# A change to a kernel

A Trainium2 kernel in raw Bass. Each change is traced through the code before it is run; then its result is given, and at the end why.

## The inputs

From the reference program:

~~~python
kernel_name = 'mk_adaln_d1_jaxref_r8_2fb08e'
~~~

The reference program's inputs, by name, type and shape:

~~~text
L0_attn_x: float32 [8, 1024, 128]
L0_attn_enc_q: float32 [8, 128, 16]
L0_attn_enc_v: float32 [8, 128, 16]
L0_attn_metric_w1: float32 [128, 64]
L0_attn_metric_b1: float32 [64]
L0_attn_metric_w2: float32 [64, 128]
L0_attn_metric_b2: float32 [128]
L0_attn_base_metric: float32 [8, 16]
L0_attn_hebb_U: float32 [8, 16, 4]
L0_attn_hebb_V: float32 [8, 4, 16]
L0_attn_decoder: float32 [128, 128]
L0_ffn_Wr: float32 [8, 128]
L0_ffn_A: float32 [8, 64, 128]
L0_ffn_Bw: float32 [8, 128, 64]
L0_c: float32 [8, 128]
L0_wmod: float32 [128, 768]
~~~

## The kernel

This version passes the check below. Parts that the changes do not touch are left out, as marked.

~~~python
from contextlib import ExitStack
import numpy as np
import concourse.bass as bass
from concourse import mybir
ALU = mybir.AluOpType
ACT = mybir.ActivationFunctionType
F32 = mybir.dt.float32
BF16 = mybir.dt.bfloat16
AX_X = mybir.AxisListType.X
P = 128
NB, T, D = 8, 1024, 128
NH, HD = 8, 16
WIN, TOPK = 64, 32
RANK = 4
NE, ER = 8, 64
NR, NG = 4, 2
TP = T + WIN
CH = P
NCH = NB * T // CH
CPB = T // CH
HALF = 512
VD = HD + 1
BIG = 1e30
GONE = -1e4
EPS_LN = 1e-5
GATE2 = 0.2 * 0.2
C_ID = 0
C_MASK = C_ID + P
C_UNF = C_MASK + 3 * NG * WIN
C_ROW = C_UNF + 2 * WIN
C_SELN = C_ROW + 3
C_SELQ = C_SELN + NG * NH
C_BLK = C_SELQ + NR * HD
C_EXP = C_BLK + NG * NR
C_END = C_EXP + NE * ER
def constants():
    c = np.zeros((P, C_END), np.float32)
    c[:, C_ID:C_ID + P] = np.eye(P, dtype=np.float32)
    i = (np.arange(P) % WIN)[:, None]
    late = (np.arange(P) >= WIN)[:, None]
    j = np.arange(WIN)[None, :]
    own = np.where(j > i, BIG, np.where(j == i, -BIG, 0.0))
    before = np.where(j > i, 0.0, BIG)
    none = np.zeros_like(own)
    first, middle, last = np.where(late, none, before), np.where(late, before, own), np.where(late, own, none)
    c[:, C_MASK:C_MASK + 3 * NG * WIN] = np.concatenate([first, first, middle, middle, last, last], 1)
    c[:, C_UNF:C_UNF + 2 * WIN] = np.concatenate([np.where(late, middle, first), np.where(late, last, middle)], 1) <= 0
    e = np.arange(P) % 32
    r = np.arange(P) // 32
    c[:, C_ROW] = np.where(e < HD, -2.0, 0.0)
    c[:, C_ROW + 1] = e == HD + 1
    c[:, C_ROW + 2] = (e == HD) | (e == HD + 1)
    for p in range(P):
        if e[p] < HD:
            for g in range(NG):
                c[p, C_SELN + g * NH + NG * r[p] + g] = -0.5
            c[p, C_SELQ + r[p] * HD + e[p]] = 1.0
    for h in range(NH):
        c[h * RANK:(h + 1) * RANK, C_BLK + (h % NG) * NR + h // NG] = 1.0
    for x in range(NE):
        c[x, C_EXP + x * ER:C_EXP + (x + 1) * ER] = 1.0
    return c
def adaln_block(nc, x, encq, encv, w1, b1, w2, b2, base, hebu, hebv, dec, wr, amat, bmat, cin, wmod, consts, out):
    ctx = ExitStack()
    def sb(name, shape, dt=F32):
        return ctx.enter_context(nc.sbuf_tensor(name, shape, dt))
    def sem(name):
        return ctx.enter_context(nc.semaphore(name))
    with ctx:
        con = sb("con", [P, C_END])
        encq_sb = sb("encq_sb", [P, NG, P])
        encv_sb = sb("encv_sb", [P, P])
# ... lines 73 to 78 left out
        hebv_sb = sb("hebv_sb", [NH * RANK, HD])
# ... lines 80 to 87 left out
        seln = con[:, C_SELN:C_SELN + NG * NH].rearrange("p (g h) -> p g h", g=NG)
        unf = con[:, C_UNF:C_UNF + 2 * WIN].rearrange("p (v j) -> p v j", v=2)
        ident_bf = sb("ident_bf", [P, P], BF16)
        mask_bf = sb("mask_bf", [P, 3 * NG * WIN], BF16)
        bias = sb("bias", [P, 4])
        hT_all = sb("hT_all", [P, NB * TP])
        qT_all = sb("qT_all", [P, NG, NB * TP])
        dec_b = sb("dec_b", [P, NB, D])
        g_b = sb("g_b", [P, NB, D])
        selheb = sb("selheb", [P, NG, 2, NR * HD])
        aS = sb("aS", [P, NG, NB])
# ... lines 99 to 105 left out
        udiag = sb("udiag", [NH * RANK, NG, NR, 32])
        vdiag = sb("vdiag", [NH * RANK, NG, NR, HD])
        key = sb("key", [P, 2, NH * WIN])
# ... lines 109 to 125 left out
        gate_er = sb("gate_er", [P, 4, NB])
        bsc = big[:].rearrange("p a s (b d) -> p (a s) b d", b=NB)
        hst = sb("hst", [P, 2, 3 * WIN])
        tst = sb("tst", [P, 2, NG, CH])
        sst = sb("sst", [P, 2, NG, 3 * WIN])
        sqs = sb("sqs", [P, 2, NG, 3 * WIN])
        nst = sb("nst", [NH, 2, 3 * WIN])
        work = sb("work", [P, 2, NH * WIN])
        m8 = sb("m8", [P, NH, 8])
        wun = big[:, 0].rearrange("p s (h j) -> p s h j", h=NH)
        wts = big[:, 1].rearrange("p s (h t) -> p s h t", h=NH)
        vst = sb("vst", [P, 4, NH, 2, VD])
        qh = sb("qh", [P, 4, NG, 2, NR * HD])
        cst = sb("cst", [P, 2, NH, VD])
        den = sb("den", [P, 2, NH])
        rden = sb("rden", [P, 2, NH])
        qsq = sb("qsq", [P, NH * HD])
# ... lines 143 to 147 left out
        hsc = sb("hsc", [P, NH])
        t1 = sb("t1", [P, NH * HD])
        t2 = sb("t2", [P, NH * HD])
        osp = sb("osp", [P, 2, NH * HD])
# ... lines 152 to 161 left out
        psD = ctx.enter_context(nc.psum_tensor("psD", [P, 4, 512], F32))
        psW = ctx.enter_context(nc.psum_tensor("psW", [P, 2, 512], F32))
        psC = ctx.enter_context(nc.psum_tensor("psC", [P, 512], F32))
        psX = ctx.enter_context(nc.psum_tensor("psX", [P, 512], F32))
        pD = psD[:, :, 0:3 * P].rearrange("p r (b x) -> p r b x", b=3)
        pV = psD[:, 0:2, 3 * P:4 * P]
        pQH = psD[:, 2:4, 3 * P:4 * P]
        pC = psC[:, 0:NH * 2 * VD]
        pO = psX[:, 2 * P:3 * P]
        pAtt = psX[:, 3 * P:4 * P]
        pN2 = psX[:, 0:P]
        pY = psX[:, P:2 * P]
        pN = psW[0:NH, 0, 0:3 * WIN]
# ... lines 175 to 179 left out
        bf_set = sem("bf_set")
# ... lines 181 to 193 left out
        selheb_ready = sem("selheb_ready")
# ... lines 195 to 201 left out
        hT_ready = sem("hT_ready")
        pq_ready = sem("pq_ready")
        q_ready = sem("q_ready")
        qsum8_ready = sem("qsum8_ready")
        pads_ready = sem("pads_ready")
# ... lines 207 to 223 left out
        ones_set = sem("ones_set")
        waits_alone = sem("waits_alone")
        opnd_ready = sem("opnd_ready")
        s_ready = sem("s_ready")
        pn_ready = sem("pn_ready")
        nst_ready = sem("nst_ready")
        rows_in = [sem("rows_in0"), sem("rows_in1")]
        dist_ready = sem("dist_ready")
        outer_ready = sem("outer_ready")
        d2_ready = sem("d2_ready")
# ... lines 234 to 236 left out
        qhs_ready = sem("qhs_ready")
# ... lines 238 to 242 left out
        wts_ready = sem("wts_ready")
# ... lines 244 to 252 left out
        mix_step = sem("mix_step")
# ... lines 254 to 269 left out
        def need(eng, s, value):
            if isinstance(value, int) and value <= 0:
                return
            eng.wait_ge(s, value)
        def wait_alone(eng, s, value):
            if isinstance(value, int) and value <= 0:
                return
            eng.wait_ge(s, value)
            if not isinstance(value, int):
                eng.sem_inc(waits_alone, 1)
        FIRST, LAST = -3, NCH + 2
        LOOP0, LOOP1, UNROLL = 5, 58, 4
        def steps(eng, step, routing=None):
            for i in range(FIRST, LOOP0):
                if routing and i <= 1:
                    routing(i)
                step(i, i % UNROLL)
            with eng.Fori(LOOP0, LOOP1, UNROLL) as i0:
                for u in range(UNROLL):
                    step(i0 + u, (LOOP0 + u) % UNROLL)
            for i in range(LOOP1 + UNROLL - 1, LAST + 1):
                step(i, i % UNROLL)
        def there(i, off):
            return not isinstance(i, int) or 0 <= i + off < NCH
        def column(k):
            return k * CH + (k // CPB) * WIN
        block = ctx.enter_context(nc.Block())
        @block.sync
        def _(sync):
            xh = x.rearrange("(n c p) d -> p n c d", c=4, p=P)
            for n in range(2):
                sync.dma_start(xp[:, n], xh[:, n]).then_inc(xp_in[n], 16)
            sync.dma_start(c_sb[:], cin).then_inc(c_in, 16)
            sync.dma_start(wmod_sb[:], wmod).then_inc(c_in, 16)
            sync.dma_start(con[:], consts).then_inc(con_in, 16)
            sync.dma_start(encq_sb[:], encq).then_inc(wq_in, 16)
            for dst, src in ((encv_sb, encv), (w1_sb, w1), (b1_sb, b1), (w2_sb, w2), (b2_sb, b2), (base_sb, base),
                             (hebu_sb, hebu), (hebv_sb, hebv), (dec_sb, dec), (wr_sb, wr), (a_sb, amat), (b_sb, bmat)):
                sync.dma_start(dst[:], src).then_inc(wts_in, 16)
            sync.dma_start(x0_sb[:], x.rearrange("(b t) d -> b t d", b=NB)[:, 0, :]).then_inc(wts_in, 16)
            for n in range(2, 4):
                sync.dma_start(xp[:, n], xh[:, n]).then_inc(xp_in[n], 16)
            with sync.Fori(4, 2 * NB - 3, 4) as n0:
                for u in range(4):
                    sync.wait_ge(xn_ready, n0 - 3 + u)
                    sync.dma_start(xp[:, u], xh[:, bass.ds(n0 + u, 1)].squeeze(1)).then_inc(xp_in[u], 16)
            xc = x.rearrange("(n p) d -> p n d", p=P)
            oc = out.rearrange("(n p) d -> p n d", p=P)
            def step(i, ph):
                k = i - 3
                if there(i, -3):
                    s = (ph - 3) % 2
                    sync.wait_ge(yo_ready, k + 1)
                    sync.dma_start(oc[:, bass.ds(k, 1)].squeeze(1), yo[:, s]).then_inc(out_in[s], 16)
                k, s = i + 3, (ph + 3) % 2
                if there(i, 3):
                    sync.wait_ge(nst_ready, k + 1)
                    for g in range(NG):
                        n_g = nst[g:NH:NG, s]
                        sync.dma_start(sst[HD:P:32, s, g, :], n_g).then_inc(rows_in[s], 16)
                        sync.dma_start(tst[HD + 1:P:32, s, g, :], nst[g:NH:NG, s, WIN:3 * WIN]).then_inc(rows_in[s], 16)
                k = i + 1
                if there(i, 1):
                    need(sync, att_ready, k - 3)
                    sync.dma_start(xs[:, (ph + 1) % 4], xc[:, bass.ds(k, 1)].squeeze(1)).then_inc(xs_in[(ph + 1) % 4], 16)
            steps(sync, step)
            for s in range(2):
                sync.wait_ge(out_in[s], 16 * NCH // 2)
        @block.gpsimd
        def _(pool):
            links = [0]
            def link(ins):
                links[0] += 1
                ins.then_inc(pool_chain, 1)
                pool.wait_ge(pool_chain, links[0])
            for col, value in enumerate((EPS_LN, 1e-8, 1.0, 0.0)):
                nc.gpsimd.memset(bias[:, col:col + 1], value).then_inc(bias_set, 1)
            nc.gpsimd.memset(udiag[:], 0.0).then_inc(ones_set, 1)
            for s in range(4):
                nc.gpsimd.memset(vst[:, s, :, :, HD:VD], 1.0).then_inc(ones_set, 1)
            pool.wait_ge(con_in, 16)
            nc.gpsimd.tensor_copy(ident_bf[:], ident).then_inc(bf_set, 1)
            nc.gpsimd.tensor_copy(mask_bf[:], con[:, C_MASK:C_MASK + 3 * NG * WIN]).then_inc(bf_set, 1)
            pool.wait_ge(wts_in, 16 * 13)
            pool.wait_ge(ones_set, 1)
            hk = NH * RANK
            for g in range(NG):
# ... lines 357 to 371 left out
            def step(i, ph):
                k, s, s4 = i - 2, ph % 2, (ph - 2) % 4
                if there(i, -2):
                    q, hb = qh[:, s4, :, 0], qh[:, s4, :, 1]
                    g2, g3, h3 = "p (g x) -> p g x", "p (g r e) -> p g r e", "p (h e) -> p h e"
                    pool.wait_ge(rnn_ready, k + 1)
                    nc.gpsimd.tensor_tensor(hsc[:], gat[:, s], rnn[:, s], ALU.mult).then_inc(mix_step, 1)
                    pool.wait_ge(mix_step, 4 * k + 1)
                    nc.gpsimd.tensor_tensor(t2[:].rearrange(g3, g=NG, r=NR), hb.rearrange("p g (r e) -> p g r e", r=NR),
                                            hsc[:].rearrange("p (g r) -> p g r", g=NG).unsqueeze(3)
                                            .broadcast_to([P, NG, NR, HD]), ALU.mult).then_inc(mix_step, 1)
                    pool.wait_ge(rden_ready, k + 1)
                    nc.gpsimd.tensor_tensor(t1[:].rearrange(h3, h=NH), cst[:, s, :, 0:HD],
                                            rden[:, s].unsqueeze(2).broadcast_to([P, NH, HD]), ALU.mult).then_inc(mix_step, 1)
                    pool.wait_ge(mix_step, 4 * k + 3)
                    nc.gpsimd.tensor_tensor(t1[:], t1[:], t2[:], ALU.add).then_inc(mix_step, 1)
                    pool.wait_ge(mix_step, 4 * k + 4)
                    need(pool, po_ready, k - 1)
                    nc.gpsimd.tensor_tensor(osp[:, s].rearrange(g2, g=NG), t1[:].rearrange(g2, g=NG), q,
                                            ALU.mult).then_inc(osp_ready, 1)
                k, s, s4 = i - 1, (ph - 1) % 2, (ph - 1) % 4
                if there(i, -1):
# ... lines 394 to 405 left out
                if there(i, 3):
                    b, c0 = k // CPB, column(k)
                    wait_alone(pool, dist_ready, k - 1)
                    win = qT_all[:, :, bass.ds(c0, 3 * WIN)]
                    nc.gpsimd.tensor_tensor(sst[:, s], win, aS[:, :, bass.ds(b, 1)].broadcast_to([P, NG, 3 * WIN]),
                                            ALU.mult).then_inc(s_ready, 1)
                    nc.gpsimd.tensor_copy(tst[:, s], qT_all[:, :, bass.ds(c0 + WIN, CH)]).then_inc(opnd_ready, 1)
                    nc.gpsimd.tensor_copy(hst[:, s], hT_all[:, bass.ds(c0, 3 * WIN)]).then_inc(opnd_ready, 1)
                    pool.wait_ge(s_ready, k + 1)
                    wait_alone(pool, pn_ready, k - 1)
                    nc.gpsimd.tensor_tensor(sqs[:, s], sst[:, s], win, ALU.mult).then_inc(opnd_ready, 1)
                k, s4 = i, ph % 4
                if there(i, 0):
                    pool.wait_ge(qhs_ready, k + 1)
                    need(pool, n2_ready, k)
                    nc.gpsimd.tensor_tensor(qsq[:].rearrange("p (g x) -> p g x", g=NG), qh[:, s4, :, 0], qh[:, s4, :, 0],
                                            ALU.mult).then_inc(qsq_ready, 1)
            def routing(i):
                if i == 1:
                    pool.wait_ge(gb_ready, 2)
            steps(pool, step, routing)
        @block.scalar
        def _(act):
# ... lines 429 to 444 left out
            def columns(n):
                return bass.ds((n // 2) * TP + WIN + (n % 2) * HALF, HALF)
# ... lines 447 to 471 left out
            act.wait_ge(pheb_ready, 2)
            for g in range(NG):
                nc.scalar.activation(selheb[:, g, 1], psX[:, 256 + g * 64:320 + g * 64], ACT.Copy).then_inc(selheb_ready, 1)
            act.wait_ge(pm1_ready, 1)
            nc.scalar.activation(h1[:], psX[0:64, 0:NB], ACT.Gelu, bias=b1_sb[:]).then_inc(h1_ready, 1)
            act.preload_act_table_set("natural_log_exp_and_others")
            act.wait_ge(p0_ready, 1)
# ... lines 479 to 490 left out
            def routing(i):
                if i == -3:
                    act.wait_ge(r0_dve, 4)
                    nc.scalar.activation(s8[:, 7, 0:1], s8[:, 6, 1:2], ACT.Ln, bias=bias[0:NB, 0:1]).then_inc(r0_act, 1)
                    act.wait_ge(r0_act, 5)
                    nc.scalar.activation(s8[:, 7, 1:2], s8[:, 7, 0:1], ACT.Exp, scale=-0.5).then_inc(r0_act, 1)
                if i == -2:
                    act.wait_ge(r0_dve, 7)
                    nc.scalar.activation(s8[:, 11], s8[:, 8], ACT.Exp, bias=s8[:, 10, 0:1]).then_inc(r0_act, 1)
            def step(i, ph):
# ... lines 501 to 507 left out
                if there(i, 1):
                    act.wait_ge(dist_ready, k + 1)
                    need(act, picked, 16 * (k - 2) + 4)
                    e = key[:, s].rearrange("p (r x) -> p r x", r=NR)
                    nc.scalar.activation(e[0:WIN], pD[0:WIN, :, 0], ACT.Relu).then_inc(outer_ready, 1)
                    nc.scalar.activation(e[WIN:P], pD[WIN:P, :, 2], ACT.Relu).then_inc(outer_ready, 1)
                if there(i, -2):
                    act.wait_ge(po_ready, i - 1)
                    nc.scalar.activation(oT[:, ph % 2], pO, ACT.Copy).then_inc(oT_ready, 1)
                if there(i, 1):
                    need(act, c_ready, k - 3)
                    nc.scalar.activation(vst[:, s4, :, :, 0:HD], pV.rearrange("p v (h e) -> p h v e", h=NH),
                                         ACT.Relu).then_inc(vst_ready, 1)
                    need(act, osp_ready, k - 3)
                    nc.scalar.activation(qh[:, s4].rearrange("p g a x -> p g (a x)"), pQH, ACT.Copy).then_inc(qhs_ready, 1)
                if there(i, -2):
                    act.wait_ge(att_ready, i - 1)
                    nc.scalar.activation(x2[:, ph % 2], pAtt, ACT.Copy).then_inc(x2_ready, 1)
                k, s = i - 3, (ph - 3) % 2
                if there(i, -3):
# ... lines 528 to 558 left out
                    nc.scalar.activation(lnn[:], n2g[:, s], ACT.Ln).then_inc(lnn_done, 1)
                    act.wait_ge(lnn_done, k + 1)
                    nc.scalar.activation(rnn[:, s], lnn[:], ACT.Exp, scale=-0.5).then_inc(rnn_ready, 1)
                k, s = i + 3, (ph + 3) % 2
                if there(i, 3):
                    act.wait_ge(pn_ready, k + 1)
                    need(act, rows_in[s], 64 * (k // 2))
                    nc.scalar.activation(nst[:, s], pN, ACT.Copy).then_inc(nst_ready, 1)
                k, s = i - 2, ph % 2
                if there(i, -2):
                    act.wait_ge(mvc_ready, k + 1)
                    nc.scalar.activation(lv_c[:], mv_c[:, s, 1:2], ACT.Ln, bias=bias[:, 0:1]).then_inc(lnc_done, 1)
                    act.wait_ge(lnc_done, k + 1)
                    nc.scalar.activation(rs_c[:, s:s + 1], lv_c[:], ACT.Exp, scale=-0.5).then_inc(rsc_ready, 1)
            steps(act, step, routing)
        @block.vector
        def _(dve):
            links = [0]
            def link(ins):
                links[0] += 1
                ins.then_inc(dve_chain, 1)
                dve.wait_ge(dve_chain, links[0])
# ... lines 581 to 699 left out
            def routing(i):
                if i == -1:
                    dve.wait_ge(r0_pe, 4)
                    lg = s8[:, 8]
                    link(v.tensor_copy(lg, psX[0:NB, 144:144 + NE]))
                    link(v.max(s8[:, 9], lg))
                    v.tensor_scalar(s8[:, 10, 0:1], s8[:, 9, 0:1], -1.0, None, ALU.mult).then_inc(r0_dve, 1)
                    link(v.tensor_scalar(s8[:, 12], lg, s8[:, 9, 1:2], None, ALU.is_gt))
                    link(v.tensor_scalar(s8[:, 13], lg, s8[:, 9, 1:2], None, ALU.is_equal))
                    link(v.tensor_copy(s8[:, 14], s8[:, 13]))
                    for sh in (1, 2, 4):
                        link(v.tensor_copy(s8[:, 15], s8[:, 14]))
                        link(v.tensor_tensor(s8[:, 14, sh:NE], s8[:, 14, sh:NE], s8[:, 15, 0:NE - sh], ALU.add))
                    link(v.tensor_reduce(s8[:, 16, 0:1], s8[:, 12], AX_X, ALU.add))
                    link(v.tensor_scalar(s8[:, 16, 1:2], s8[:, 16, 0:1], -1.0, 2.0, ALU.mult, ALU.add))
                    link(v.tensor_scalar(s8[:, 17], s8[:, 14], s8[:, 16, 1:2], None, ALU.is_le))
                    link(v.tensor_tensor(s8[:, 17], s8[:, 17], s8[:, 13], ALU.mult))
                    link(v.tensor_tensor(s8[:, 17], s8[:, 17], s8[:, 12], ALU.add))
                    dve.wait_ge(r0_act, 7)
                    link(v.tensor_tensor(s8[:, 18], s8[:, 11], s8[:, 17], ALU.mult))
                    link(v.tensor_reduce(s8[:, 19, 0:1], s8[:, 18], AX_X, ALU.add))
                    link(v.reciprocal(s8[:, 19, 1:2], s8[:, 19, 0:1]))
                    v.tensor_scalar(s8[:, 20], s8[:, 18], s8[:, 19, 1:2], None, ALU.mult).then_inc(r0_dve, 1)
                    dve.wait_ge(r0_pe, 5)
                    v.tensor_copy(gateT[:], psX[0:NE, 152:152 + NB]).then_inc(r0_dve, 1)
                    dve.wait_ge(r0_pe, 6)
                    link(v.tensor_copy(gate_er[:].rearrange("p k b -> p (k b)"), psX[:, 160:160 + 4 * NB]))
                if i == 0:
                    for kt in range(4):
                        v.tensor_tensor(bsc[:, kt], b_sb[:, kt].unsqueeze(1).broadcast_to([P, NB, D]),
                                        gate_er[:, kt].unsqueeze(2).broadcast_to([P, NB, D]), ALU.mult).then_inc(bsc_ready, 1)
                if i == 1:
                    for half, bank in enumerate((psC, psX)):
                        four = slice(4 * half, 4 * half + 4)
                        dve.wait_ge(pG_ready, half + 1)
                        link(v.tensor_tensor(mI[:], bank[:].rearrange("p (b d) -> p b d", b=4),
                                             ident.unsqueeze(1).broadcast_to([P, 4, D]), ALU.add))
                        v.tensor_tensor(g_b[:, four], g_b[:, four], mI[:], ALU.mult).then_inc(gb_ready, 1)
                        if half == 0:
                            dve.wait_ge(gb_ready, 1)
            def rounds(i, ph, rnd):
                s = ph % 2
                src = key[:, s] if rnd == 0 else work[:, s]
                for half in range(2):
                    wait_alone(dve, picked, 16 * i + 4 * (rnd - 1) + 3 + half)
                    for h in range(4 * half, 4 * half + 4):
                        last = v.max(m8[:, h], src[:, h * WIN:(h + 1) * WIN])
                    last.then_inc(picked, 1)
                for half in range(2):
                    wait_alone(dve, picked, 16 * i + 4 * rnd + 1 + half)
                    for h in range(4 * half, 4 * half + 4):
                        cols = slice(h * WIN, (h + 1) * WIN)
                        last = v.match_replace(work[:, s, cols], m8[:, h], src[:, cols], GONE)
                    last.then_inc(picked, 1)
            def step(i, ph):
                if there(i, 0):
                    dve.wait_ge(key_ready, i + 1)
                    wait_alone(dve, w_ready, i - 1)
                    rounds(i, ph, 0)
                k, s = i - 3, (ph - 3) % 2
                if there(i, -3):
                    dve.wait_ge(rsc_ready, k + 1)
                    need(dve, pn2_ready, k - 1)
                    v.tensor_scalar(n_c[:, s], x2[:, s], mv_c[:, s, 0:1], rs_c[:, s:s + 1], ALU.subtract,
                                    ALU.mult).then_inc(nc_ready, 1)
                k, s = i - 1, (ph - 1) % 2
                if there(i, -1):
                    dve.wait_ge(qsq_ready, k + 1)
                    need(dve, n2g_ready, 2 * (k - 1))
                    v.tensor_reduce(n2[:, s], qsq[:].rearrange("p (h e) -> p h e", h=NH), AX_X, ALU.add).then_inc(n2_ready, 1)
                if there(i, 0):
                    rounds(i, ph, 1)
                k, s = i + 1, (ph + 1) % 2
                if there(i, 1):
                    dve.wait_ge(qhs_ready, k + 1)
                    e = key[:, s].rearrange("p (r x) -> p r x", r=NR)
                    v.scalar_tensor_tensor(out=e, in0=pD[:, :, 1], scalar=0.0, in1=e, op0=ALU.max, op1=ALU.min).then_inc(d2_ready, 1)
                if there(i, 0):
                    rounds(i, ph, 2)
                k, s = i - 2, ph % 2
                if there(i, -2):
                    dve.wait_ge(x2_ready, k + 1)
                    v.bn_stats(st_c[:], x2[:, s]).then_inc(stc_ready, 1)
                    wait_alone(dve, stc_ready, k + 1)
                    v.bn_aggr(mv_c[:, s], st_c[:]).then_inc(mvc_ready, 1)
                if there(i, 0):
                    rounds(i, ph, 3)
                k, s = i - 1, (ph - 1) % 2
                if there(i, -1):
                    dve.wait_ge(cst_ready, 2 * (k + 1))
                    need(dve, rden_ready, k - 1)
                    v.tensor_scalar(den[:, s], cst[:, s, :, HD], 1e-8, None, ALU.add).then_inc(den_done, 1)
                    dve.wait_ge(den_done, k + 1)
                    v.reciprocal(rden[:, s], den[:, s]).then_inc(rden_ready, 1)
            steps(dve, step, routing)
        @block.tensor
        def _(pe):
# ... lines 797 to 804 left out
            pe.wait_ge(con_in, 16)
            pe.wait_ge(diag_ready, 2 * NG)
            for g in range(NG):
                mm(psX[:, 256 + g * 64:320 + g * 64], udiag[:, g].rearrange("k r e -> k (r e)"),
                   vdiag[:, g].rearrange("k r e -> k (r e)"), start=True, stop=True).then_inc(pheb_ready, 1)
            pe.wait_ge(wq_in, 16)
            pe.wait_ge(modn_ready, 2)
# ... lines 812 to 834 left out
            def gate_rows(pr):
                pe.wait_ge(gates_n_ready, 1)
                need(pe, gatew_ready, pr)
                for j in range(2):
                    last = mm(psC[:, j * 256:(j + 1) * 256], con[0:NB, 2 * pr + j:2 * pr + j + 1].broadcast_to([NB, P]),
                              gn[:].rearrange("b u d -> b (u d)"), start=True, stop=True)
                last.then_inc(pgate_ready, 1)
            gate_rows(0)
            pe.wait_ge(wts_in, 16 * 13)
            pe.wait_ge(sig_ready, 1)
            pe.wait_ge(selheb_ready, 2 * NG)
            for g in range(NG):
                last = mm(psX[0:64, 0:NB], w1_sb[:, g], sig[:, g], start=(g == 0), stop=(g == NG - 1))
            last.then_inc(pm1_ready, 1)
            pe.wait_ge(q_ready, 4 * NB)
            first = slice(WIN, NB * TP, TP)
            for g in range(NG):
                o = psW[0:NB, 1, 0:256].rearrange("p (a g x) -> p a g x", a=2, g=NG)[:, :, g]
                mm(o, qT_all[:, g, first], selheb[:, g], start=True, stop=True)
            mm(psW[0:NB, 1, 256:384], hT_all[:, first], encv_sb[:], start=True, stop=True).then_inc(p0_ready, 1)
            pe.wait_ge(h1_ready, 1)
            for g in range(NG):
# ... lines 857 to 866 left out
            pe.wait_ge(r0_dve, 5)
            nc.tensor.transpose(psX[:, 136:136 + NB], z8[:, 8], con[0:NB, 0:NB]).then_inc(r0_pe, 1)
            pe.wait_ge(bf_set, 2)
            def routing(i):
                if i == -2:
                    pe.wait_ge(r0_dve, 6)
                    mm(psX[0:NB, 144:144 + NE], h0T[:], wr_sb[:], start=True, stop=True).then_inc(r0_pe, 1)
                    pe.wait_ge(r0_dve, 8)
                    nc.tensor.transpose(psX[0:NE, 152:152 + NB], s8[:, 20], con[0:NB, 0:NB]).then_inc(r0_pe, 1)
                    pe.wait_ge(r0_dve, 9)
                    for kt in range(4):
                        last = mm(psX[:, 160 + kt * NB:160 + (kt + 1) * NB], con[0:NE, C_EXP + kt * P:C_EXP + (kt + 1) * P],
                                  gateT[:], start=True, stop=True)
                    last.then_inc(r0_pe, 1)
                if i == 1:
                    pe.wait_ge(bsc_ready, 4)
                    pe.wait_ge(gatew_ready, NB // 2)
                    for half, bank in enumerate((psC, psX)):
                        for kt in range(4):
                            last = mm(bank[:], a_sb[:, kt], bsc[:, kt, 4 * half:4 * half + 4].rearrange("p b d -> p (b d)"),
                                      start=(kt == 0), stop=(kt == 3))
                        last.then_inc(pG_ready, 1)
                    pe.wait_ge(gb_ready, 2)
            def step(i, ph):
# ... lines 891 to 919 left out
                if there(i, -1):
                    need(pe, cst_ready, 2 * k)
                    pe.wait_ge(vst_ready, k + 1)
                    for h in range(NH):
                        if h % 4 == 0:
                            pe.wait_ge(wts_ready, 2 * k + 1 + h // 4)
                        hc = (h % NG) * NR + h // NG
                        last = mm(pC[:, hc * 2 * VD:(hc + 1) * 2 * VD], wts[:, s, h],
                                  vst[:, s4, hc].rearrange("p v e -> p (v e)"), start=True, stop=True)
                    last.then_inc(c_ready, 1)
                k, s = i + 2, (ph + 2) % 2
                if there(i, 2):
                    pe.wait_ge(rows_in[s], 64 * (k // 2) + 64)
                    need(pe, d2_ready, k)
                    for r in range(NR):
                        mm(psD[:, r, 0:3 * P], ident_bf[:], mask_bf[:], start=True, stop=False, skip_group_check=True)
                    for g in range(NG):
                        for r in range(NR):
                            row = slice(32 * r, 32 * r + HD + 2)
                            mm(pD[:, r, :, g * WIN:(g + 1) * WIN], tst[row, s, g],
                               sst[row, s, g].rearrange("p (b j) -> p b j", b=3),
                               start=False, stop=(g == NG - 1), skip_group_check=True)
                    mm(pV[:, 0], hst[:, s, 0:2 * WIN], encv_sb[:], start=True, stop=True)
                    mm(pV[:, 1], hst[:, s, WIN:3 * WIN], encv_sb[:], start=True, stop=True)
                    for g in range(NG):
                        last = mm(pQH[:, g], tst[:, s, g], selheb[:, g].rearrange("p a x -> p (a x)"), start=True, stop=True)
                    last.then_inc(dist_ready, 1)
                k, s = i + 3, (ph + 3) % 2
                if there(i, 3):
                    pe.wait_ge(opnd_ready, 3 * (k + 1))
                    need(pe, nst_ready, k)
                    for g in range(NG):
                        last = mm(pN, seln[:, g], sqs[:, s, g], start=(g == 0), stop=(g == NG - 1))
                    last.then_inc(pn_ready, 1)
            steps(pe, step, routing)
def kernel(**inputs):
    import concourse.bacc as bacc
    from concourse.bass_utils import run_bass_kernel_spmd
    a = {k.replace("L0_", ""): np.asarray(v) for k, v in inputs.items()}
    def padded(w):
        w = w.reshape(w.shape[:-1] + (NR, NG, HD))
        w = np.moveaxis(w, -2, -3)
        w = np.pad(w, [(0, 0)] * (w.ndim - 1) + [(0, 32 - HD)])
        return w.reshape(w.shape[:-3] + (NG, P))
    def grouped(w):
        return w.reshape((NR, NG, HD) + w.shape[1:]).swapaxes(0, 1).reshape(w.shape)
    encq = a["attn_enc_q"].transpose(1, 0, 2).reshape(D, P)
    arrays = {
        "x": a["attn_x"].reshape(NB * T, D),
        "encq": padded(encq),
        "encv": grouped(a["attn_enc_v"].transpose(0, 2, 1).reshape(P, D)).T,
        "w1": padded(a["attn_metric_w1"].T).transpose(2, 1, 0),
        "b1": a["attn_metric_b1"].reshape(64, 1),
        "w2": padded(a["attn_metric_w2"]),
        "b2": padded(a["attn_metric_b2"]).T,
        "base": padded(a["attn_base_metric"].reshape(P)).T,
        "hebu": a["attn_hebb_U"].transpose(0, 2, 1).reshape(NH * RANK, HD),
        "hebv": a["attn_hebb_V"].reshape(NH * RANK, HD),
        "dec": grouped(a["attn_decoder"]),
        "wr": a["ffn_Wr"].T,
        "amat": a["ffn_A"].reshape(4, P, D).transpose(1, 0, 2),
        "bmat": a["ffn_Bw"].transpose(0, 2, 1).reshape(4, P, D).transpose(1, 0, 2),
        "cin": a["c"].T,
        "wmod": a["wmod"],
        "consts": constants(),
    }
    nc = bacc.Bacc("TRN2", target_bir_lowering=False, num_devices=1)
    arrays = {f"in_{k}": np.ascontiguousarray(v) for k, v in arrays.items()}
    args = [nc.dram_tensor(k, v.shape, F32, kind="ExternalInput").ap() for k, v in arrays.items()]
    args.append(nc.dram_tensor("out_0", (NB * T, D), F32, kind="ExternalOutput").ap())
    adaln_block(nc, *args)
    r = run_bass_kernel_spmd(nc, [arrays], core_ids=[0])
    return r.results[0]["out_0"].reshape(NB, T, D)
~~~

## The check

Each version is built for the chip and then run in the instruction-level simulator with its race detector on. The run must end, and the outputs must be finite and agree with the reference within bounds. A version can fail by a data race, a semaphore race, a deadlock, NaN or inf, wrong values, a read of memory that it has not written, or a refusal by the build. The simulator fills memory that was never written with NaN and refuses most reads of bytes that still belong to an earlier tile. The race detector takes semaphore waits and drains, with what follows from them, as order. Queue order serves between TensorE's matmuls and transposes, except in the row-tile case below; on another engine it does not order a compute instruction's write after an earlier compute instruction's read, whatever the distance. It also counts as data races, when nothing orders them, two engines on one PSUM bank and 32-partition quadrant, reads included; two matmuls from different row tiles of one tiling mode into one bank and quadrant; and two Pool instructions in which different Q7 cores both read or both write the same 16 partitions, the cores being counted from each operand's start partition. A wait on an engine's compute instruction covers its earlier compute instructions. Most reads of SBUF or PSUM bytes last written under another tensor's name are refused, padding included.

## Change 1, to the kernel above

~~~diff
--- before.py
+++ after.py
@@ -20,17 +20,19 @@
 CPB = T // CH
 HALF = 512
 VD = HD + 1
+SW = 3 * WIN + 2 * HD
 BIG = 1e30
 GONE = -1e4
 EPS_LN = 1e-5
 GATE2 = 0.2 * 0.2
 C_ID = 0
 C_MASK = C_ID + P
-C_UNF = C_MASK + 3 * NG * WIN
+C_UNF = C_MASK + SW
 C_ROW = C_UNF + 2 * WIN
 C_SELN = C_ROW + 3
 C_SELQ = C_SELN + NG * NH
-C_BLK = C_SELQ + NR * HD
+C_SELE = C_SELQ + NR * HD
+C_BLK = C_SELE + HD
 C_EXP = C_BLK + NG * NR
 C_END = C_EXP + NE * ER
 def constants():
@@ -43,7 +45,7 @@
     before = np.where(j > i, 0.0, BIG)
     none = np.zeros_like(own)
     first, middle, last = np.where(late, none, before), np.where(late, before, own), np.where(late, own, none)
-    c[:, C_MASK:C_MASK + 3 * NG * WIN] = np.concatenate([first, first, middle, middle, last, last], 1)
+    c[:, C_MASK:C_MASK + 3 * WIN] = np.concatenate([first, middle, last], 1)
     c[:, C_UNF:C_UNF + 2 * WIN] = np.concatenate([np.where(late, middle, first), np.where(late, last, middle)], 1) <= 0
     e = np.arange(P) % 32
     r = np.arange(P) // 32
@@ -55,6 +57,7 @@
             for g in range(NG):
                 c[p, C_SELN + g * NH + NG * r[p] + g] = -0.5
             c[p, C_SELQ + r[p] * HD + e[p]] = 1.0
+            c[p, C_SELE + e[p]] = 1.0
     for h in range(NH):
         c[h * RANK:(h + 1) * RANK, C_BLK + (h % NG) * NR + h // NG] = 1.0
     for x in range(NE):
@@ -88,7 +91,7 @@
         seln = con[:, C_SELN:C_SELN + NG * NH].rearrange("p (g h) -> p g h", g=NG)
         unf = con[:, C_UNF:C_UNF + 2 * WIN].rearrange("p (v j) -> p v j", v=2)
         ident_bf = sb("ident_bf", [P, P], BF16)
-        mask_bf = sb("mask_bf", [P, 3 * NG * WIN], BF16)
+        mask_bf = sb("mask_bf", [P, SW], BF16)
         bias = sb("bias", [P, 4])
         hT_all = sb("hT_all", [P, NB * TP])
         qT_all = sb("qT_all", [P, NG, NB * TP])
@@ -126,8 +129,8 @@
         gate_er = sb("gate_er", [P, 4, NB])
         bsc = big[:].rearrange("p a s (b d) -> p (a s) b d", b=NB)
         hst = sb("hst", [P, 2, 3 * WIN])
-        tst = sb("tst", [P, 2, NG, CH])
-        sst = sb("sst", [P, 2, NG, 3 * WIN])
+        tst = sb("tst", [P, 2, NR, NG, CH])
+        sst = sb("sst", [P, 2, NG, SW])
         sqs = sb("sqs", [P, 2, NG, 3 * WIN])
         nst = sb("nst", [NH, 2, 3 * WIN])
         work = sb("work", [P, 2, NH * WIN])
@@ -135,7 +138,7 @@
         wun = big[:, 0].rearrange("p s (h j) -> p s h j", h=NH)
         wts = big[:, 1].rearrange("p s (h t) -> p s h t", h=NH)
         vst = sb("vst", [P, 4, NH, 2, VD])
-        qh = sb("qh", [P, 4, NG, 2, NR * HD])
+        qh = sb("qh", [P, 4, NH, 2 * HD])
         cst = sb("cst", [P, 2, NH, VD])
         den = sb("den", [P, 2, NH])
         rden = sb("rden", [P, 2, NH])
@@ -163,9 +166,9 @@
         psW = ctx.enter_context(nc.psum_tensor("psW", [P, 2, 512], F32))
         psC = ctx.enter_context(nc.psum_tensor("psC", [P, 512], F32))
         psX = ctx.enter_context(nc.psum_tensor("psX", [P, 512], F32))
-        pD = psD[:, :, 0:3 * P].rearrange("p r (b x) -> p r b x", b=3)
-        pV = psD[:, 0:2, 3 * P:4 * P]
-        pQH = psD[:, 2:4, 3 * P:4 * P]
+        pH = psD[:].rearrange("p r (g x) -> p (r g) x", g=NG)
+        pQH = pH[:, :, 3 * WIN:SW]
+        pV = pH[:, :, SW:SW + 2 * HD]
         pC = psC[:, 0:NH * 2 * VD]
         pO = psX[:, 2 * P:3 * P]
         pAtt = psX[:, 3 * P:4 * P]
@@ -277,6 +280,7 @@
             eng.wait_ge(s, value)
             if not isinstance(value, int):
                 eng.sem_inc(waits_alone, 1)
+        ROWS_IN = 16 * (1 + NR + NG + NR)
         FIRST, LAST = -3, NCH + 2
         LOOP0, LOOP1, UNROLL = 5, 58, 4
         def steps(eng, step, routing=None):
@@ -323,15 +327,25 @@
                     sync.dma_start(oc[:, bass.ds(k, 1)].squeeze(1), yo[:, s]).then_inc(out_in[s], 16)
                 k, s = i + 3, (ph + 3) % 2
                 if there(i, 3):
+                    c0 = column(k)
+                    need(sync, dist_ready, k - 1)
+                    sync.dma_start(hst[:, s], hT_all[:, bass.ds(c0, 3 * WIN)]).then_inc(rows_in[s], 16)
+                    for r in range(NR):
+                        rows = slice(32 * r, 32 * r + HD + 1)
+                        sync.dma_start(tst[rows, s, r], qT_all[rows, :, bass.ds(c0 + WIN, CH)]).then_inc(rows_in[s], 16)
                     sync.wait_ge(nst_ready, k + 1)
                     for g in range(NG):
-                        n_g = nst[g:NH:NG, s]
-                        sync.dma_start(sst[HD:P:32, s, g, :], n_g).then_inc(rows_in[s], 16)
-                        sync.dma_start(tst[HD + 1:P:32, s, g, :], nst[g:NH:NG, s, WIN:3 * WIN]).then_inc(rows_in[s], 16)
+                        sync.dma_start(sst[HD:P:32, s, g, 0:3 * WIN], nst[g:NH:NG, s]).then_inc(rows_in[s], 16)
+                    for r in range(NR):
+                        sync.dma_start(tst[32 * r + HD + 1:32 * r + HD + 2, s, r], nst[NG * r:NG * (r + 1), s, WIN:3 * WIN]).then_inc(rows_in[s], 16)
                 k = i + 1
                 if there(i, 1):
                     need(sync, att_ready, k - 3)
                     sync.dma_start(xs[:, (ph + 1) % 4], xc[:, bass.ds(k, 1)].squeeze(1)).then_inc(xs_in[(ph + 1) % 4], 16)
+            sync.wait_ge(pads_ready, 2 * NB)
+            sync.wait_ge(q_ready, 4 * NB)
+            sync.wait_ge(hT_ready, 2 * NB)
+            sync.wait_ge(ones_set, 7)
             steps(sync, step)
             for s in range(2):
                 sync.wait_ge(out_in[s], 16 * NCH // 2)
@@ -347,9 +361,12 @@
             nc.gpsimd.memset(udiag[:], 0.0).then_inc(ones_set, 1)
             for s in range(4):
                 nc.gpsimd.memset(vst[:, s, :, :, HD:VD], 1.0).then_inc(ones_set, 1)
+            nc.gpsimd.memset(tst[:], 0.0).then_inc(ones_set, 1)
             pool.wait_ge(con_in, 16)
+            nc.gpsimd.tensor_copy(sst[:, :, :, 3 * WIN:3 * WIN + HD].rearrange("p s g e -> p (s g) e"),
+                                  con[:, C_SELE:C_SELE + HD].unsqueeze(1).broadcast_to([P, 2 * NG, HD])).then_inc(ones_set, 1)
             nc.gpsimd.tensor_copy(ident_bf[:], ident).then_inc(bf_set, 1)
-            nc.gpsimd.tensor_copy(mask_bf[:], con[:, C_MASK:C_MASK + 3 * NG * WIN]).then_inc(bf_set, 1)
+            nc.gpsimd.tensor_copy(mask_bf[:], con[:, C_MASK:C_MASK + SW]).then_inc(bf_set, 1)
             pool.wait_ge(wts_in, 16 * 13)
             pool.wait_ge(ones_set, 1)
             hk = NH * RANK
@@ -372,14 +389,13 @@
             def step(i, ph):
                 k, s, s4 = i - 2, ph % 2, (ph - 2) % 4
                 if there(i, -2):
-                    q, hb = qh[:, s4, :, 0], qh[:, s4, :, 1]
-                    g2, g3, h3 = "p (g x) -> p g x", "p (g r e) -> p g r e", "p (h e) -> p h e"
+                    q, hb = qh[:, s4, :, 0:HD], qh[:, s4, :, HD:2 * HD]
+                    h3 = "p (h e) -> p h e"
                     pool.wait_ge(rnn_ready, k + 1)
                     nc.gpsimd.tensor_tensor(hsc[:], gat[:, s], rnn[:, s], ALU.mult).then_inc(mix_step, 1)
                     pool.wait_ge(mix_step, 4 * k + 1)
-                    nc.gpsimd.tensor_tensor(t2[:].rearrange(g3, g=NG, r=NR), hb.rearrange("p g (r e) -> p g r e", r=NR),
-                                            hsc[:].rearrange("p (g r) -> p g r", g=NG).unsqueeze(3)
-                                            .broadcast_to([P, NG, NR, HD]), ALU.mult).then_inc(mix_step, 1)
+                    nc.gpsimd.tensor_tensor(t2[:].rearrange(h3, h=NH), hb, hsc[:].unsqueeze(2).broadcast_to([P, NH, HD]),
+                                            ALU.mult).then_inc(mix_step, 1)
                     pool.wait_ge(rden_ready, k + 1)
                     nc.gpsimd.tensor_tensor(t1[:].rearrange(h3, h=NH), cst[:, s, :, 0:HD],
                                             rden[:, s].unsqueeze(2).broadcast_to([P, NH, HD]), ALU.mult).then_inc(mix_step, 1)
@@ -387,7 +403,7 @@
                     nc.gpsimd.tensor_tensor(t1[:], t1[:], t2[:], ALU.add).then_inc(mix_step, 1)
                     pool.wait_ge(mix_step, 4 * k + 4)
                     need(pool, po_ready, k - 1)
-                    nc.gpsimd.tensor_tensor(osp[:, s].rearrange(g2, g=NG), t1[:].rearrange(g2, g=NG), q,
+                    nc.gpsimd.tensor_tensor(osp[:, s].rearrange(h3, h=NH), t1[:].rearrange(h3, h=NH), q,
                                             ALU.mult).then_inc(osp_ready, 1)
                 k, s, s4 = i - 1, (ph - 1) % 2, (ph - 1) % 4
                 if there(i, -1):
@@ -407,18 +423,16 @@
                     b, c0 = k // CPB, column(k)
                     wait_alone(pool, dist_ready, k - 1)
                     win = qT_all[:, :, bass.ds(c0, 3 * WIN)]
-                    nc.gpsimd.tensor_tensor(sst[:, s], win, aS[:, :, bass.ds(b, 1)].broadcast_to([P, NG, 3 * WIN]),
+                    nc.gpsimd.tensor_tensor(sst[:, s, :, 0:3 * WIN], win, aS[:, :, bass.ds(b, 1)].broadcast_to([P, NG, 3 * WIN]),
                                             ALU.mult).then_inc(s_ready, 1)
-                    nc.gpsimd.tensor_copy(tst[:, s], qT_all[:, :, bass.ds(c0 + WIN, CH)]).then_inc(opnd_ready, 1)
-                    nc.gpsimd.tensor_copy(hst[:, s], hT_all[:, bass.ds(c0, 3 * WIN)]).then_inc(opnd_ready, 1)
                     pool.wait_ge(s_ready, k + 1)
                     wait_alone(pool, pn_ready, k - 1)
-                    nc.gpsimd.tensor_tensor(sqs[:, s], sst[:, s], win, ALU.mult).then_inc(opnd_ready, 1)
+                    nc.gpsimd.tensor_tensor(sqs[:, s], sst[:, s, :, 0:3 * WIN], win, ALU.mult).then_inc(opnd_ready, 1)
                 k, s4 = i, ph % 4
                 if there(i, 0):
                     pool.wait_ge(qhs_ready, k + 1)
                     need(pool, n2_ready, k)
-                    nc.gpsimd.tensor_tensor(qsq[:].rearrange("p (g x) -> p g x", g=NG), qh[:, s4, :, 0], qh[:, s4, :, 0],
+                    nc.gpsimd.tensor_tensor(qsq[:].rearrange("p (h e) -> p h e", h=NH), qh[:, s4, :, 0:HD], qh[:, s4, :, 0:HD],
                                             ALU.mult).then_inc(qsq_ready, 1)
             def routing(i):
                 if i == 1:
@@ -472,6 +486,9 @@
             act.wait_ge(pheb_ready, 2)
             for g in range(NG):
                 nc.scalar.activation(selheb[:, g, 1], psX[:, 256 + g * 64:320 + g * 64], ACT.Copy).then_inc(selheb_ready, 1)
+            for s in range(2):
+                nc.scalar.activation(sst[:, s, :, 3 * WIN + HD:SW], psX[:, 384:384 + NG * HD].rearrange("p (g e) -> p g e", g=NG),
+                                     ACT.Copy).then_inc(selheb_ready, 1)
             act.wait_ge(pm1_ready, 1)
             nc.scalar.activation(h1[:], psX[0:64, 0:NB], ACT.Gelu, bias=b1_sb[:]).then_inc(h1_ready, 1)
             act.preload_act_table_set("natural_log_exp_and_others")
@@ -508,18 +525,18 @@
                 if there(i, 1):
                     act.wait_ge(dist_ready, k + 1)
                     need(act, picked, 16 * (k - 2) + 4)
-                    e = key[:, s].rearrange("p (r x) -> p r x", r=NR)
-                    nc.scalar.activation(e[0:WIN], pD[0:WIN, :, 0], ACT.Relu).then_inc(outer_ready, 1)
-                    nc.scalar.activation(e[WIN:P], pD[WIN:P, :, 2], ACT.Relu).then_inc(outer_ready, 1)
+                    e = key[:, s].rearrange("p (h j) -> p h j", h=NH)
+                    nc.scalar.activation(e[0:WIN], pH[0:WIN, :, 0:WIN], ACT.Relu).then_inc(outer_ready, 1)
+                    nc.scalar.activation(e[WIN:P], pH[WIN:P, :, 2 * WIN:3 * WIN], ACT.Relu).then_inc(outer_ready, 1)
                 if there(i, -2):
                     act.wait_ge(po_ready, i - 1)
                     nc.scalar.activation(oT[:, ph % 2], pO, ACT.Copy).then_inc(oT_ready, 1)
                 if there(i, 1):
                     need(act, c_ready, k - 3)
-                    nc.scalar.activation(vst[:, s4, :, :, 0:HD], pV.rearrange("p v (h e) -> p h v e", h=NH),
+                    nc.scalar.activation(vst[:, s4, :, :, 0:HD], pV.rearrange("p h (v e) -> p h v e", v=2),
                                          ACT.Relu).then_inc(vst_ready, 1)
                     need(act, osp_ready, k - 3)
-                    nc.scalar.activation(qh[:, s4].rearrange("p g a x -> p g (a x)"), pQH, ACT.Copy).then_inc(qhs_ready, 1)
+                    nc.scalar.activation(qh[:, s4], pQH, ACT.Copy).then_inc(qhs_ready, 1)
                 if there(i, -2):
                     act.wait_ge(att_ready, i - 1)
                     nc.scalar.activation(x2[:, ph % 2], pAtt, ACT.Copy).then_inc(x2_ready, 1)
@@ -559,17 +576,17 @@
                     nc.scalar.activation(lnn[:], n2g[:, s], ACT.Ln).then_inc(lnn_done, 1)
                     act.wait_ge(lnn_done, k + 1)
                     nc.scalar.activation(rnn[:, s], lnn[:], ACT.Exp, scale=-0.5).then_inc(rnn_ready, 1)
-                k, s = i + 3, (ph + 3) % 2
-                if there(i, 3):
-                    act.wait_ge(pn_ready, k + 1)
-                    need(act, rows_in[s], 64 * (k // 2))
-                    nc.scalar.activation(nst[:, s], pN, ACT.Copy).then_inc(nst_ready, 1)
                 k, s = i - 2, ph % 2
                 if there(i, -2):
                     act.wait_ge(mvc_ready, k + 1)
                     nc.scalar.activation(lv_c[:], mv_c[:, s, 1:2], ACT.Ln, bias=bias[:, 0:1]).then_inc(lnc_done, 1)
                     act.wait_ge(lnc_done, k + 1)
                     nc.scalar.activation(rs_c[:, s:s + 1], lv_c[:], ACT.Exp, scale=-0.5).then_inc(rsc_ready, 1)
+                k, s = i + 3, (ph + 3) % 2
+                if there(i, 3):
+                    act.wait_ge(pn_ready, k + 1)
+                    need(act, rows_in[s], ROWS_IN * (k // 2))
+                    nc.scalar.activation(nst[:, s], pN, ACT.Copy).then_inc(nst_ready, 1)
             steps(act, step, routing)
         @block.vector
         def _(dve):
@@ -772,8 +789,8 @@
                 k, s = i + 1, (ph + 1) % 2
                 if there(i, 1):
                     dve.wait_ge(qhs_ready, k + 1)
-                    e = key[:, s].rearrange("p (r x) -> p r x", r=NR)
-                    v.scalar_tensor_tensor(out=e, in0=pD[:, :, 1], scalar=0.0, in1=e, op0=ALU.max, op1=ALU.min).then_inc(d2_ready, 1)
+                    e = key[:, s].rearrange("p (h j) -> p h j", h=NH)
+                    v.scalar_tensor_tensor(out=e, in0=pH[:, :, WIN:2 * WIN], scalar=0.0, in1=e, op0=ALU.max, op1=ALU.min).then_inc(d2_ready, 1)
                 if there(i, 0):
                     rounds(i, ph, 2)
                 k, s = i - 2, ph % 2
@@ -805,6 +822,8 @@
             pe.wait_ge(con_in, 16)
             pe.wait_ge(diag_ready, 2 * NG)
             for g in range(NG):
+                mm(psX[:, 384 + g * HD:384 + (g + 1) * HD], udiag[:, g].rearrange("k r e -> k (r e)"), hebv_sb[:],
+                   start=True, stop=True)
                 mm(psX[:, 256 + g * 64:320 + g * 64], udiag[:, g].rearrange("k r e -> k (r e)"),
                    vdiag[:, g].rearrange("k r e -> k (r e)"), start=True, stop=True).then_inc(pheb_ready, 1)
             pe.wait_ge(wq_in, 16)
@@ -842,15 +861,15 @@
             gate_rows(0)
             pe.wait_ge(wts_in, 16 * 13)
             pe.wait_ge(sig_ready, 1)
-            pe.wait_ge(selheb_ready, 2 * NG)
+            pe.wait_ge(selheb_ready, 2 * NG + 2)
             for g in range(NG):
                 last = mm(psX[0:64, 0:NB], w1_sb[:, g], sig[:, g], start=(g == 0), stop=(g == NG - 1))
             last.then_inc(pm1_ready, 1)
             pe.wait_ge(q_ready, 4 * NB)
             first = slice(WIN, NB * TP, TP)
             for g in range(NG):
-                o = psW[0:NB, 1, 0:256].rearrange("p (a g x) -> p a g x", a=2, g=NG)[:, :, g]
-                mm(o, qT_all[:, g, first], selheb[:, g], start=True, stop=True)
+                o = psW[0:NB, 1, 0:256].rearrange("p (a r g e) -> p a r g e", a=2, r=NR, g=NG)[:, :, :, g]
+                mm(o, qT_all[:, g, first], selheb[:, g].rearrange("p a (r e) -> p a r e", r=NR), start=True, stop=True)
             mm(psW[0:NB, 1, 256:384], hT_all[:, first], encv_sb[:], start=True, stop=True).then_inc(p0_ready, 1)
             pe.wait_ge(h1_ready, 1)
             for g in range(NG):
@@ -867,6 +886,7 @@
             pe.wait_ge(r0_dve, 5)
             nc.tensor.transpose(psX[:, 136:136 + NB], z8[:, 8], con[0:NB, 0:NB]).then_inc(r0_pe, 1)
             pe.wait_ge(bf_set, 2)
+            pe.wait_ge(ones_set, 7)
             def routing(i):
                 if i == -2:
                     pe.wait_ge(r0_dve, 6)
@@ -923,34 +943,34 @@
                     for h in range(NH):
                         if h % 4 == 0:
                             pe.wait_ge(wts_ready, 2 * k + 1 + h // 4)
-                        hc = (h % NG) * NR + h // NG
-                        last = mm(pC[:, hc * 2 * VD:(hc + 1) * 2 * VD], wts[:, s, h],
-                                  vst[:, s4, hc].rearrange("p v e -> p (v e)"), start=True, stop=True)
+                        last = mm(pC[:, h * 2 * VD:(h + 1) * 2 * VD], wts[:, s, h],
+                                  vst[:, s4, h].rearrange("p v e -> p (v e)"), start=True, stop=True)
                     last.then_inc(c_ready, 1)
-                k, s = i + 2, (ph + 2) % 2
-                if there(i, 2):
-                    pe.wait_ge(rows_in[s], 64 * (k // 2) + 64)
-                    need(pe, d2_ready, k)
-                    for r in range(NR):
-                        mm(psD[:, r, 0:3 * P], ident_bf[:], mask_bf[:], start=True, stop=False, skip_group_check=True)
-                    for g in range(NG):
-                        for r in range(NR):
-                            row = slice(32 * r, 32 * r + HD + 2)
-                            mm(pD[:, r, :, g * WIN:(g + 1) * WIN], tst[row, s, g],
-                               sst[row, s, g].rearrange("p (b j) -> p b j", b=3),
-                               start=False, stop=(g == NG - 1), skip_group_check=True)
-                    mm(pV[:, 0], hst[:, s, 0:2 * WIN], encv_sb[:], start=True, stop=True)
-                    mm(pV[:, 1], hst[:, s, WIN:3 * WIN], encv_sb[:], start=True, stop=True)
-                    for g in range(NG):
-                        last = mm(pQH[:, g], tst[:, s, g], selheb[:, g].rearrange("p a x -> p (a x)"), start=True, stop=True)
-                    last.then_inc(dist_ready, 1)
                 k, s = i + 3, (ph + 3) % 2
                 if there(i, 3):
-                    pe.wait_ge(opnd_ready, 3 * (k + 1))
-                    need(pe, nst_ready, k)
+                    pe.wait_ge(opnd_ready, k + 1)
+                    need(pe, wts_ready, 2 * (i if isinstance(i, int) and i < NCH else k - 3))
                     for g in range(NG):
                         last = mm(pN, seln[:, g], sqs[:, s, g], start=(g == 0), stop=(g == NG - 1))
                     last.then_inc(pn_ready, 1)
+                k, s = i + 2, (ph + 2) % 2
+                if there(i, 2):
+                    pe.wait_ge(rows_in[s], ROWS_IN * (k // 2) + ROWS_IN)
+                    need(pe, d2_ready, k)
+                    for r in range(NR):
+                        bank = psD[:, r].rearrange("p (g x) -> p g x", g=NG)
+                        mm(bank[:, :, 0:SW], ident_bf[:], mask_bf[:].unsqueeze(1).broadcast_to([P, NG, SW]), start=True,
+                           stop=False, skip_group_check=True)
+                        for g in range(NG):
+                            mm(bank[:, g, 0:SW], tst[:, s, r, g], sst[:, s, g], start=False, stop=(g == NG - 1),
+                               skip_group_check=True)
+                    for v in range(2):
+                        for r in range(NR):
+                            bank = psD[:, r].rearrange("p (g x) -> p g x", g=NG)
+                            last = mm(bank[:, :, SW + v * HD:SW + (v + 1) * HD], hst[:, s, v * WIN:(v + 2) * WIN],
+                                      encv_sb[:, r * NG * HD:(r + 1) * NG * HD].rearrange("p (g e) -> p g e", g=NG),
+                                      start=True, stop=True)
+                    last.then_inc(dist_ready, 1)
             steps(pe, step, routing)
 def kernel(**inputs):
     import concourse.bacc as bacc
@@ -961,13 +981,11 @@
         w = np.moveaxis(w, -2, -3)
         w = np.pad(w, [(0, 0)] * (w.ndim - 1) + [(0, 32 - HD)])
         return w.reshape(w.shape[:-3] + (NG, P))
-    def grouped(w):
-        return w.reshape((NR, NG, HD) + w.shape[1:]).swapaxes(0, 1).reshape(w.shape)
     encq = a["attn_enc_q"].transpose(1, 0, 2).reshape(D, P)
     arrays = {
         "x": a["attn_x"].reshape(NB * T, D),
         "encq": padded(encq),
-        "encv": grouped(a["attn_enc_v"].transpose(0, 2, 1).reshape(P, D)).T,
+        "encv": a["attn_enc_v"].transpose(0, 2, 1).reshape(P, D).T,
         "w1": padded(a["attn_metric_w1"].T).transpose(2, 1, 0),
         "b1": a["attn_metric_b1"].reshape(64, 1),
         "w2": padded(a["attn_metric_w2"]),
@@ -975,7 +993,7 @@
         "base": padded(a["attn_base_metric"].reshape(P)).T,
         "hebu": a["attn_hebb_U"].transpose(0, 2, 1).reshape(NH * RANK, HD),
         "hebv": a["attn_hebb_V"].reshape(NH * RANK, HD),
-        "dec": grouped(a["attn_decoder"]),
+        "dec": a["attn_decoder"],
         "wr": a["ffn_Wr"].T,
         "amat": a["ffn_A"].reshape(4, P, D).transpose(1, 0, 2),
         "bmat": a["ffn_Bw"].transpose(0, 2, 1).reshape(4, P, D).transpose(1, 0, 2),
~~~

### Trace

1. The diff, hunk by hunk.
- Constants: `SW` = 192 + 32 = 224. The mask shrinks from 384 to 224 columns, and `C_SELE` adds 16 columns.
- Buffers: `mask_bf` [P,224]. `tst` gains an NR axis, `sst` rows are 224 wide, `qh` is head-major.
- PSUM: `pH` is psD as [P,8,256]. `pQH` takes columns 192:224 and `pV` columns 224:256.
- Sync: `ROWS_IN`; hst and tst loaded by DMA; new waits before `steps`.
- Pool: memset of `tst`, SELE copy into `sst`; hst and tst copies removed; head-major mix operands.
- ScalarE: two copies into `sst` from psX 384:416; relu and copy views; the nst block moves to the end of the step.
- VectorE: the d2 view.
- TensorE: heb matmuls; `selheb_ready` 6; p0 layout; `ones_set` 7; natural order in pC. The pN block moves before the distance block, and `need(pe, nst_ready, k)` becomes a `wts_ready` wait. The distance block is rebuilt.
- Host: `grouped` removed.

2. Space. `tst` goes from 2048 to 8192 B per partition, `sst` from 3072 to 3584. `con` loses 144 columns (576 B) and `mask_bf` loses 320 B. Net growth is about 5.8 KB. Several allocations are left out, so no total can be formed.

3. Are the distance matmuls right? Per bank, the identity matmul writes 2 × 224 = 448 columns, within 512, with start=True. Two matmuls then add, with K = 128. `tst[:, s, r, g]` is nonzero only in rows 32r..32r+17, because the memset zeroes the rest and the DMAs write only 17 + 1 rows. `sst` rows of other heads meet zeros. Columns 192:208 hold SELE and give q; 208:224 hold U^T V and give the Hebbian term. Rows 16 and 17 of those columns are zero: SELE is set only for e < HD, and `udiag` is memset to zero outside the left-out fills. The mask constant is zero there too. The values are consistent.

4. Does the V matmul's start=True damage the distances? The Trainium skill's PSUM page says that first_mm clears bits over the bank, not data. The V matmuls come after every accumulation in the bank, and their columns 224:256 are disjoint. Nothing accumulates later, so the sums stay.

5. First writes. `ones_set` increments: udiag 1, vst 4, tst 1, sst 1, total 7. Sync and TensorE both wait for 7. The heb columns of `sst` come from ScalarE with `selheb_ready` 5 and 6, and TensorE waits for `2 * NG + 2` = 6. Sources qT_all and hT_all are awaited through q_ready 32, hT_ready 16 and pads_ready 16. The pads_ready increments are left out.

6. `rows_in` counts. hst 1, tst rows 4, sst 2, norm rows 4, total 11 DMAs, 11 × 16 = 176 = `ROWS_IN`. Chunk 0 waits for 176 on slot 0, chunk 2 for 352, chunk 63 for 176 × 32 = 5632. Could batch k's early DMAs meet an older wait? Batch k is issued after dist_ready ≥ k-1, which TensorE raises only after waiting for batch k-2's full count. ScalarE's wait for `ROWS_IN * (k // 2)` is therefore already met by old increments alone. No semaphore race there.

7. Slot reuse of tst, hst and sst. The DMA for chunk k needs dist_ready k-1, meaning chunk k-2 has been consumed. Pool's sst write has the same wait. The sst row DMA follows nst_ready k+1, which follows pn_ready, which follows opnd_ready (sqs, the last Pool reader). Ordered.

8. Deadlock? In step i TensorE issues pN(i+3), then dist(i+2). The latter needs nst(i+2), copied in ScalarE step i-1 from pN(i+2) of TensorE step i-1. Before that copy, ScalarE waits for mvc of chunk i-3, already in the pipeline. Pool's sqs(i+3) needs dist_ready i+2, that is dist(i+1), from TensorE step i-1. No cycle shows in the printed lines.

9. Head order. key is (r, g, j) = h natural both before and after. vst, qh, pC, t1 and osp become natural, and `dec` and `encv` lose `grouped` with them. The p0 output uses `(a r g e)`, natural too. How gat is built is left out.

10. The removed wait. Is pN(k) still ordered after ScalarE's read of pN(k-1)? Both use `psW[0:NH, 0, 0:3 * WIN]`, one bank and quadrant. The old line was `need(pe, nst_ready, k)`. The new one waits for wts_ready 2i, and `need` skips it at i ≤ 0, so k = 1, 2, 3 have no such wait.

11. k = 1, i = -2. TensorE's routing(-2) waits for r0_dve 8. VectorE raises that after `dve.wait_ge(r0_act, 7)`, and the seventh r0_act is in ScalarE's routing(-2), after ScalarE step -3 with nst(0). Closed by that chain.

12. k = 2, i = -1. TensorE has no routing at -1. It waits for opnd_ready 3, then writes pN(2). Pool's sqs(2) waited for dist_ready ≥ 1 and pn_ready ≥ 1. dist(0) waited for rows_in[0] ≥ 176, whose DMAs waited for nst_ready ≥ 1, meaning nst(0). d2_ready has value 0 at k = 0, so it is skipped. The read to protect is nst(1), in ScalarE step -2, waiting for pn_ready 2. None of these chains contains nst(1). rows_in[1] would cover it, but that wait now stands after pN, in dist(1).

13. k = 3, i = 0. sqs(3) needs dist_ready 2; dist(1) needs rows_in[1] (nst(1)) and d2_ready 1 (qhs(0), earlier in ScalarE step -1). nst(2) comes at the end of ScalarE step -1, so it is uncovered as well. Moving nst last in the step puts it behind the very copies that d2 relies on.

14. Steady state, i ≥ 1. TensorE's wts_ready 2i was already awaited in the pC block. If ScalarE raises it in step i, it covers nst(i+2) from step i-1. The writer of wts and the psW transposes are left out. The left-out TensorE lines could hold a further nst_ready wait, but psW work for chunk i-1 would naturally be guarded by `there(i, -1)`, false at i = -1 and 0.

15. DMA shapes: `tst[32r+17:32r+18, s, r]` is [1,2,128] against nst [2,128], both 256 elements. The partition stays in dim 0. The Trainium skill does not say how the builder treats differing ranks.

16. Weighing. The distance layout, counts and first writes hold. The fault met first is pN(2) against ScalarE's read of pN(1): a TensorE write and a ScalarE read of one psW bank and quadrant with no printed wait between them, at i = -1 and again at i = 0. The forecast is a data race. What stays open is a wait in the left-out TensorE lines and the DMA shape rule.

Verdict before the run: it fails with a data race (chance of passing: 27 in 100).

### Result

The version failed with a data race.

~~~text
PsumBankConflict: PSUM bank conflict (core 0): PE WRITE(psW) and the earlier Activation READ(psW) both use PSUM bank 4, partitions 0-31, and nothing orders them: the earlier instruction is Activation instruction #101 and engine PE is only synchronized with Activation instructions through #100.
Prior Instruction I-1384 : ACT Activation wait:S[pn_ready]>=2 out=[dt.float32@nst_set+192:[[384, 8], [1, 192]]] in=[dt.float32@psW_set:[[1024, 8], [1, 192]], 0, 1, 0] func=ActivationFunctionType.Copy  update:S[nst_ready]++1
Current Instruction I-4200 :  PE Matmult wait:S[opnd_ready]>=3 out=[dt.float32@psW_set:[[1024, 8], [1, 192]]] in=[dt.float32@sqs_set:[[768, 128], [1, 192]], dt.float32@con_set+483:[[1099, 128], [1, 8]]] start_tensor_calc=True stop_tensor_calc=False tile_size=(128, 32) tile_position=(0, 0) 
~~~

## Trying a fix

Step 12 found this: the Matmult waiting for opnd_ready>=3 is pN(2), and Activation #101, waiting for pn_ready>=2, is the copy of pN(1) into nst. Step 13 gives the same gap for k = 3. The pN block needs its nst_ready wait back, beside the wts_ready wait.

~~~diff
--- before.py
+++ after.py
@@ -950,4 +950,5 @@
                 if there(i, 3):
                     pe.wait_ge(opnd_ready, k + 1)
+                    need(pe, nst_ready, k)
                     need(pe, wts_ready, 2 * (i if isinstance(i, int) and i < NCH else k - 3))
                     for g in range(NG):
~~~

nst_ready k orders ScalarE's read of pN(k-1) before pN(k), k = 1 to 3 included. No deadlock should follow: the distance block just below already needs nst(k-1) through rows_in, and that copy needs nothing from pN(k). The order of pN and distance blocks stays. The remaining risk is a second fault: left-out psW transposes against the later nst copy, psX reuse during setup, or a DMA shape. Chance of passing: 80 in 100.

The patched version passed the check.

The run confirms that `need(pe, nst_ready, k)` closes the race and builds no deadlock; the patched version was not run on a chip. It cures the fault: pN(k) now follows ScalarE's read of pN(k-1) at every k from 1, k = 3 included. The pN block stays ahead of the distance block. The forecast's doubts about psW and psX rested on left-out lines, and none showed in the run.

## Why change 1 failed

The check's rule decides the case: a TensorE write and a ScalarE read of one PSUM bank and quadrant need an order. For pN(2) and pN(3) the kernel above had two guards: the `nst_ready` wait itself, and dist(k-1), whose `rows_in` wait implies nst(k-1), ahead of pN(k).

The Trainium skill's PSUM page adds that two engines on one bank and quadrant at once raise `PSUM_COLLISION`, and that the colliding reads mostly get wrong data. By the code, pN(2) starts with start=True, so without an overlap it could still replace the sums of pN(1) before they are read. The kernel can therefore give wrong values on a chip.

The trace in hindsight. The forecast before the first run was right. Step 12 decided it, naming the exact pair. Step 13 is false in its last sentence: "Moving nst last in the step puts it behind the very copies that d2 relies on". The nst block already followed the `qhs_ready` copy; the move only carries it past the `mvc_ready` block, which `there(i, -2)` skips at i = -1. The second place, pN(3) at i = 0, is not in the printed message and rests on the printed lines alone; the patched version guards it with `nst_ready` 3. Step 14 guessed about left-out TensorE lines; for i = -1 the message shows that no wait there helped. The DMA shape doubt of step 15 is settled for build and simulator.

To carry over. When a reader's completion wait is replaced by a later stage's semaphore, or the write is moved ahead of a wait, evaluate the waits that remain for the first trips, where a value may be zero or less, and trace whether any of them reaches the other engine's last read of that PSUM bank and quadrant.
